# A change to a kernel

A Trainium2 kernel in raw Bass. Each change is traced through the code before it is run; then its result is given, and at the end why.

## The inputs

From the reference program:

~~~python
kernel_name = 'mk_adaln_d1_jaxref_r8_e7a46e'
~~~

The reference program's inputs, by name, type and shape:

~~~text
L0_attn_x: float32 [4, 512, 256]
L0_attn_wq: float32 [2048, 256]
L0_attn_wk: float32 [2048, 256]
L0_attn_wv: float32 [2048, 256]
L0_attn_wo: float32 [256, 2048]
L0_attn_q_norm_w: float32 [128]
L0_attn_k_norm_w: float32 [128]
L0_attn_rope_cos: float32 [256, 64]
L0_attn_rope_sin: float32 [256, 64]
L0_ffn_gate_weight: float32 [64, 256]
L0_ffn_Wg: float32 [64, 176, 256]
L0_ffn_Wu: float32 [64, 176, 256]
L0_ffn_Wd: float32 [64, 256, 176]
L0_ffn_Sg: float32 [352, 256]
L0_ffn_Su: float32 [352, 256]
L0_ffn_Sd: float32 [256, 352]
L0_c: float32 [4, 256]
L0_wmod: float32 [256, 1536]
~~~

## The kernel

This version passes the check below. Parts that the changes do not touch are left out, as marked.

~~~python
from contextlib import ExitStack
import concourse.bass as bass
from concourse import mybir
F32 = mybir.dt.float32
I32 = mybir.dt.int32
U32 = mybir.dt.uint32
F32R = mybir.dt.float32r
ALU = mybir.AluOpType
ACT = mybir.ActivationFunctionType
X = mybir.AxisListType.X
P = 128
B, T, D = 4, 512, 256
TT = T // P
NT = B * TT
NTOK = B * T
KC = D // P
H, DH = 16, 128
CAP = 50.0
E, M = 64, 176
MC = 88
MS = 352
K, NG, GS, TG = 6, 8, 8, 3
C = 96
MSC = [(0, 128), (128, 128), (256, 96)]
OFF = [0, 512, 1024, 896]
PW = 1536
EARLY = 4
RING = 8
ORING = 4
XR = 8
MR = 96
AHEAD = 7
SIDE = 12
STEPS = 58
RW = 322
TOK = D + E
NACC = 2
NACT = 5
SKIP = 8192.0
NOTOK = 4096
SPREAD = {9: (0, 3), 10: (3, 4), 11: (7, 4), 12: (11, 1), 13: (12, 4), 14: (16, 4), 15: (20, 4)}
def build(nc, x, wqkv, wo, qkw, cossin, ct, wmod, gate, sgu, sd, wgu, wd, out):
    with ExitStack() as ctx:
        def sb(name, shape, dt=F32):
            return ctx.enter_context(nc.sbuf_tensor(name, shape, dt))
        def sem(name):
            return ctx.enter_context(nc.semaphore(name))
        ps = ctx.enter_context(nc.psum_tensor("ps", [P, 8, 512], F32))
        h2_d = nc.dram_tensor("h2_rows", (NTOK, D), F32, kind="Internal").ap()
        buf_d = nc.dram_tensor("slot_rows", (E * C, RW), F32, kind="Internal").ap()
        h2t_d = nc.dram_tensor("h2_transposed", (B, P, KC * T), F32, kind="Internal").ap()
        acc_d = [nc.dram_tensor(f"acc{a}", (NTOK, D), F32, kind="Internal").ap() for a in range(NACC)]
        mod_d = nc.dram_tensor("mod_rows", (B, 4, D), F32, kind="Internal").ap()
        o95_d = nc.dram_tensor("last_rows", (E, D), F32, kind="Internal").ap()
        xs = sb("xs", [P, NT, D])
        rows = sb("rows", [P, B, 4, D])
        modt = sb("modt", [P, 4, B])
# ... lines 58 to 68 left out
        def part(n):
            v = arena2[:, at[0]:at[0] + n]
            at[0] += n
            return v
        hth = sb("hth", [P, KC, T], F32R)
        htl = sb("htl", [P, KC, T], F32R)
        wh = sb("wh", [P, KC, 3 * DH], F32R)
        wl = sb("wl", [P, KC, 3 * DH], F32R)
        xn = sb("xn", [P, TT, D])
# ... lines 78 to 92 left out
        wmods = part(KC * 6 * D).rearrange("p (k n) -> p k n", k=KC)
        mrow = part(4 * D)[0:B].rearrange("p (c d) -> p c d", c=4)
# ... lines 95 to 138 left out
        sc = sb("sc", [P, KC, B])
# ... lines 140 to 163 left out
        def gu_place(v):
            return v.rearrange("p (k m) -> p k m", k=KC)
        def wd_place(v):
            return v.rearrange("p (m d) -> p m d", m=2)
# ... lines 168 to 203 left out
        def cnt(b, n):
            return b * H + (n + 1)
        def head(n):
            return n % H if isinstance(n, int) else n
        def some(count):
            return not (isinstance(count, int) and count <= 0)
        def has_before(b):
            return not (isinstance(b, int) and b == 0)
        def is_last(b):
            return isinstance(b, int) and b == B - 1
        def ln1(b):
            return 0 if isinstance(b, int) and b == 0 else 2 * b - 1
        def ln2(b):
            return 2 * B - 1 if is_last(b) else 2 * b + 2
        def vslot(n):
            return n % 4
        SB = 4
        def sbank(b):
            return 6 if is_last(b) else SB
        @block.sync
        def _(sp):
            sp.dma_start(cts[:], ct).then_inc(s["ld_c"], 16)
            xr, nf = x.rearrange("(i p) d -> p i d", p=P), 3
            sp.dma_start(xs[:, 0:TT, :], xr[:, 0:TT, :]).then_inc(s["ld_x0"], 16)
            sp.dma_start(wmods[:, :, 0:2 * D], wmod[:, :, 0:2 * D]).then_inc(s["ld_wmod"], 16)
            sp.dma_start(wq[:, :, 0:nf, :], wqkv[:, :, 0:nf, :]).then_inc(s["ld_wq0"], 16)
            sp.dma_start(wmods[:, :, 2 * D:6 * D], wmod[:, :, 2 * D:6 * D]).then_inc(s["ld_wmod2"], 16)
            sp.dma_start(qkws[:], qkw).then_inc(s["ld_small"], 16)
            sp.dma_start(css[:], cossin).then_inc(s["ld_small"], 16)
# ... lines 233 to 246 left out
            sp.wait_ge(s["mrow_rdy"], 1)
            sp.dma_start(mod_d, mrow).then_inc(s["mrow_out"], 16)
            sp.wait_ge(s["mrow_out"], 16)
            sp.dma_start(rows[:].rearrange("p b c d -> p (b c d)"),
# ... lines 251 to 253 left out
            def batch_out(b):
                sp.wait_ge(s["hmod"], 2 * b + 2)
                sp.dma_start(h2_rows[:, bass.ds(b, 1)].squeeze(1), pay[:, :, 0:D]).then_inc(s["h2_out"], 16)
                sp.wait_ge(s["h2s_rdy"], b + 1)
                sp.dma_start(h2t_d[bass.ds(b, 1)].squeeze(0), h2s.rearrange("p k t -> p (k t)")).then_inc(s["h2t_out"], 16)
# ... lines 259 to 291 left out
            def gate_up(base, u):
                sp.wait_ge(s["gu_ps"], base + (u + 1))
                sp.dma_start(wgus[u % RING], wgu[bass.ds(base + (RING + u), 1)].squeeze(0)).then_inc(w_in[u % RING], 16)
            def last_row(base, u):
                sp.wait_ge(s["orow_rdy"], base + (u + 1))
                sp.dma_start(o95_d[bass.ds(base + u, 1)], orow[C - 1:C, u % ORING, :]).then_inc(o95s[u % ORING], 16)
            def down(base, u):
                sp.wait_ge(s["dn_ps"], base + (u + 1))
                sp.dma_start(wds[u % RING], wd[bass.ds(base + (RING + u), 1)].squeeze(0)).then_inc(w_in[u % RING], 16)
            def sp_period(base, u):
                first = isinstance(base, int) and base == 0
                last = isinstance(base, int) and base == E - XR
                if not last:
                    gate_up(base, u)
                if not (first and u < 2):
                    if not last or u < 2:
                        down(base, u - 2)
                    last_row(base, u - 2)
# ... lines 310 to 332 left out
        def _(pool):
            def hold(c):
                pool.tensor_tensor(holdp[:, c:c + 1], neghalf[:, 0:1], neghalf[:, 0:1], ALU.mult)
# ... lines 336 to 354 left out
            def ln_rstd(l):
                pool.wait_ge(s["aggr"], TT * (l + 1))
                hold(3)
                pool.tensor_scalar(rstd[:], mv[:, :, 1], 1e-5, None, ALU.add).then_inc(s["var_eps"], 1)
                pool.wait_ge(s["var_eps"], l + 1)
                pool.tensor_tensor(rstd[:], rstd[:], neghalf[:, 0:TT], ALU.pow).then_inc(s["rstd_rdy"], 1)
            def norms(b, n):
                pool.wait_ge(s["ss_rdy"], cnt(b, n))
                hold(2)
                pool.tensor_scalar(rtmp[:], ss[:], 1.0 / DH, 1e-6, ALU.mult, ALU.add).then_inc(s["r_tmp"], 1)
                pool.wait_ge(s["r_tmp"], cnt(b, n))
                pool.tensor_tensor(rn[:, bass.ds(head(n), 1), :].squeeze(1), rtmp[:], neghalf[:], ALU.pow).then_inc(s["r_rdy"], 1)
            def mask(b, n):
                pool.wait_ge(s["expd"], cnt(b, n))
                hold(0 if not isinstance(n, int) or n % 2 else 4)
                d = prob[:].rearrange("p (a c) -> p a c", a=3)[:, :, 0:P]
                pool.affine_select(out=d, in_=d, compare_op=ALU.is_ge, fill=0.0, base=0,
                                   pattern=[[0, 3], [1, P]], channel_multiplier=-1).then_inc(s["p_rdy"], 1)
                d = prob[:, OFF[3]:OFF[3] + P]
                pool.affine_select(out=d, in_=d, compare_op=ALU.is_ge, fill=0.0, base=0,
                                   pattern=[[1, P]], channel_multiplier=-1).then_inc(s["p_rdy"], 1)
            def table(ks):
                for i, k in ks:
                    pool.indirect_dma_start(buf_d, bass.IndirectOffsetOnAxis(ap=sloti[:, i * K + k:i * K + k + 1], axis=0),
                                            pay[:, i, :], None, bounds_check=E * C - 1, oob_is_err=False).then_inc(s["tabw"], 16)
            ik = [(i, k) for i in range(TT) for k in range(K)]
            def period(b, p):
# ... lines 382 to 419 left out
            pool.wait_ge(s["lrow_rdy"], 2)
            pool.indirect_dma_start(lrow[:, 0:D], None, h2_d, bass.IndirectOffsetOnAxis(ap=lidx[:, 0:1], axis=0),
                                    bounds_check=NTOK - 1, oob_is_err=False).then_inc(s["last_gat"], 16)
            for i in range(TT // 2, TT):
                pool.wait_ge(s["slot_rdy"], TT * (B - 1) + i + 1)
                table(ik[i * K:(i + 1) * K])
            for e in range(E):
                pool.wait_ge(xg_in[e % XR], 16 * (e // XR + 1))
                pool.wait_ge(s["orow_rdy"], e + 1)
                if e >= NACC:
                    pool.wait_ge(ys[e % NACC], 16 * (e // NACC))
                pool.indirect_dma_start(acc_d[e % NACC], bass.IndirectOffsetOnAxis(ap=xg[0:C, e % XR, TOK:TOK + 1].bitcast(I32), axis=0),
                                        orow[0:C, e % ORING, :], None, bounds_check=NTOK - 1, oob_is_err=False,
                                        compute_op=ALU.add).then_inc(ys[e % NACC], 16)
        @block.scalar
        def _(a):
            act_ = nc.scalar.activation
            a.wait_ge(s["ld_c"], 16)
            act_(sc[:], cts[:], ACT.Silu).then_inc(s["silu_c"], 1)
            a.wait_ge(s["silu_c"], 1)
            a.wait_ge(s["modt_ps"], 1)
            act_(modt[:].rearrange("p j b -> p (j b)"), ps[:, 0, 0:4 * B], ACT.Tanh).then_inc(s["modt_sb"], 1)
            a.wait_ge(s["modt_sb"], 1)
            act_(modt[:].rearrange("p j b -> p (j b)"), ps[:, 0, 0:4 * B], ACT.Copy).then_inc(s["modt_sb"], 1)
            def take(b, n):
                a.wait_ge(s["qkv_rdy"], cnt(b, n))
                if some(cnt(b, n - 1)):
                    a.wait_ge(s["ss_rdy"], cnt(b, n - 1))
                act_(sq, ps[:, 0:TT, 0:2 * DH].rearrange("p i (c d) -> p i c d", c=2), ACT.Square).then_inc(s["squared"], 1)
                act_(kr, ps[:, 0:TT, DH:2 * DH], ACT.Copy).then_inc(s["k_copied"], 1)
                dst = vx[:, bass.ds(vslot(n) * TT * (DH + 1), TT * (DH + 1))].rearrange("p (i d) -> p i d", i=TT)[:, :, 0:DH]
                a.wait_ge(s["ones_rdy"], 1)
                act_(dst, ps[:, 0:TT, 2 * DH:3 * DH], ACT.Copy).then_inc(s["v_copied"], 1)
            def h_high(b):
                if has_before(b):
                    a.wait_ge(s["qkv_rdy"], cnt(b - 1, H - 1))
                a.wait_ge(s["h_full"], KC * (b + 1))
                act_(hth[:], xn[:].rearrange("p i d -> p (i d)").rearrange("p (k t) -> p k t", k=KC), ACT.Copy).then_inc(s["h_high"], 1)
            def weights_high(b, n):
                if some(cnt(b, n - 1)):
                    a.wait_ge(s["qkv_rdy"], cnt(b, n - 1))
                act_(wh[:], wq[:, :, bass.ds(head(n), 1), :].squeeze(2), ACT.Copy).then_inc(s["wh_rdy"], 1)
            def cap(b, n):
                for q, (j, w) in ((1, (0, 512)), (2, (1, 384)), (2, (3, 128)), (3, (2, 256))):
                    a.wait_ge(s["s_rdy"], 3 * cnt(b, n) + (q - 3))
                    act_(prob[:, OFF[j]:OFF[j] + w], sflat[:, OFF[j]:OFF[j] + w], ACT.Tanh,
                         scale=rn[:, bass.ds(head(n), 1), TT + j:TT + j + 1].squeeze(1)).then_inc(s["capped"], 1)
            def exps(b, n):
                a.wait_ge(s["capped"], 4 * cnt(b, n))
                act_(prob[:, 0:1280], prob[:, 0:1280], ACT.Exp, scale=CAP).then_inc(s["expd"], 1)
            def out_t(b, n):
                a.wait_ge(s["ot_ps"], cnt(b, n))
                act_(ot, ps[:, 7, :], ACT.Copy).then_inc(s["ot_rdy"], 1)
            def qk_high(b, n):
                if some(cnt(b, n - 1)):
                    a.wait_ge(s["s_rdy"], 3 * cnt(b, n - 1))
                a.wait_ge(s["qt_ps"], cnt(b, n))
                act_(qth[:], ps[:, 2, :], ACT.Copy).then_inc(s["qth_rdy"], 1)
                a.wait_ge(s["kt_ps"], cnt(b, n))
                act_(kth[:], ps[:, 3, :], ACT.Copy, scale=g[:, bass.ds(head(n), 1)]).then_inc(s["kth_rdy"], 1)
            def h2_static(b):
                a.wait_ge(s["xt_ps"], ln2(b) + 1)
                act_(h2s, ps[:, sbank(b):sbank(b) + KC, :], ACT.Copy).then_inc(s["h2s_rdy"], 1)
            def route_exp(b):
                a.wait_ge(s["soft"], b + 1)
                for i in range(TT):
                    ins = act_(lg[:, i, :], ps[:, sbank(b), i * E:(i + 1) * E], ACT.Exp, bias=mx[:, i:i + 1], accum_out=rs[:, i:i + 1])
                ins.then_inc(s["rt_exp"], 1)
            def route_probs(b):
                a.wait_ge(s["sum_inv"], b + 1)
                for i in range(TT):
                    ins = act_(pay[:, i, D:TOK], lg[:, i, :], ACT.Copy, scale=rs[:, i:i + 1])
                ins.then_inc(s["probs"], 1)
            def period(b, p):
# ... lines 494 to 504 left out
                if not (is_last(b) and isinstance(p, int) and p >= H - 2):
                    take(b, p + 2)
                    if static and p == H - 3 and not is_last(b):
                        h_high(b + 1)
                    if not (is_last(b) and static and p == H - 3):
                        weights_high(b, p + 3)
# ... lines 511 to 515 left out
            weights_high(0, 0)
            h_high(0)
            take(0, 0)
            weights_high(0, 1)
# ... lines 520 to 535 left out
            def shared_silu(j):
                mw = MSC[j % 3][1]
                a.wait_ge(s["sg_ps"], j + 1)
                if j >= 2:
                    a.wait_ge(s["sa_rdy"], j - 1)
                act_(sg[0:mw, j % 2, :], ps[0:mw, 2 * (j % 2), :], ACT.Silu).then_inc(s["sg_act"], 1)
            shared_silu(0)
            shared_silu(1)
            out_t(B - 1, H - 1)
            shared_silu(2)
            shared_silu(3)
            act_(warm[:], neghalf[:, 0:1], ACT.Exp)
            h2_static(B - 1)
            route_exp(B - 1)
# ... lines 550 to 552 left out
            def e_xgt(e, base):
                a.wait_ge(s["tr1_ps"], base + e + 1)
                act_(xgt[:, e % 2], ps[:, 0, 0:KC * C].rearrange("p (k c) -> p k c", k=KC), ACT.Copy).then_inc(s["xgt_rdy"], 1)
            def e_silu(e, base):
                a.wait_ge(s["gu_ps"], base + e + 1)
                act_(gact[:, e % 2], ps[0:C, 1 + e % 2, 0:M], ACT.Silu).then_inc(s["gact_rdy"], 1)
            def e_orow(e, base):
                a.wait_ge(s["dn_ps"], base + e + 1)
                if isinstance(base, int):
                    if e >= ORING:
                        a.wait_ge(ys[e % NACC], 16 * ((e - ORING) // NACC + 1))
                        a.wait_ge(o95s[e % ORING], 16 * (e // ORING))
                else:
                    a.wait_ge(ys[e % NACC], (base + e - ORING + NACC - e % NACC) * (16 // NACC))
                    a.wait_ge(o95s[e % ORING], (base + e - e % ORING) * (16 // ORING))
                act_(orow[:, e % ORING, :], ps[0:C, 4 + e % 2, 0:D], ACT.Copy,
                     scale=xg[0:C, e % XR, bass.ds(D + (base + e), 1)]).then_inc(s["orow_rdy"], 1)
            def e_rows(e, base):
                n = e + XR - ORING
                if isinstance(base, int):
                    a.wait_ge(ys[e % NACC], 16 * ((base + e - ORING) // NACC + 1))
                else:
                    a.wait_ge(ys[e % NACC], (base + e - ORING + NACC - e % NACC) * (16 // NACC))
                a.dma_start(xg[0:C, n % XR, :], buf_d[bass.ds((base + n) * C, C), :]).then_inc(xg_in[n % XR], 16)
            def e_period(e, base):
                if e == 0 and isinstance(base, int):
                    e_xgt(0, 0)
                if not (isinstance(base, int) and base + e + 1 >= E):
                    e_xgt(e + 1, base)
                e_silu(e, base)
                if not (isinstance(base, int) and base + e < 2):
                    e_orow(e - 2, base) if e >= 2 or isinstance(base, int) else e_orow(e - 2 + XR, base - XR)
                if not isinstance(base, int) or ORING <= base + e < E - (XR - ORING):
                    e_rows(e, base)
# ... lines 587 to 596 left out
        def _(v):
            tt, ts, cp = nc.vector.tensor_tensor, nc.vector.tensor_scalar, nc.vector.tensor_copy
            def hold(c):
                nc.vector.memset(holdv[:, c:c + 1], 0.0)
            def ln_stats(l, b):
                for i in range(TT):
                    nc.vector.bn_stats(bst[:, i, :], xs[:, bass.ds(b * TT + i, 1), :].squeeze(1)).then_inc(s["stats"], 1)
                v.wait_ge(s["stats"], TT * (l + 1))
                hold(1)
                for i in range(TT):
                    nc.vector.bn_aggr(mv[:, i, :], bst[:, i, :]).then_inc(s["aggr"], 1)
            def ln_norm(l, b):
                v.wait_ge(s["aggr"], TT * (l + 1))
                v.wait_ge(s["rstd_rdy"], l + 1)
                for i in range(TT):
                    ts(xn[:, i, :], xs[:, bass.ds(b * TT + i, 1), :].squeeze(1), mv[:, i, 0:1], rstd[:, i:i + 1],
                       ALU.subtract, ALU.mult).then_inc(s["xn_rdy"], 1)
            def h_modulated(b):
                v.wait_ge(s["xt_ps"], ln1(b) + 1)
                for k in range(KC):
                    ts(full[:, k, :], ps[:, (SB if has_before(b) else 0) + k, :], modt[:, 2 + k, bass.ds(b, 1)], modt[:, k, bass.ds(b, 1)], ALU.mult, ALU.add).then_inc(s["h_full"], 1)
            full = xn[:].rearrange("p i d -> p (i d)").rearrange("p (k t) -> p k t", k=KC)
            def h_low(b):
                v.wait_ge(s["h_full"], KC * (b + 1))
                v.wait_ge(s["h_high"], b + 1)
                tt(htl[:], full, hth[:].bitcast(F32), ALU.subtract).then_inc(s["ht_rdy"], KC)
            def weights_low(b, n):
                v.wait_ge(s["wh_rdy"], cnt(b, n))
                tt(wl[:], wq[:, :, bass.ds(head(n), 1), :].squeeze(2), wh[:].bitcast(F32), ALU.subtract).then_inc(s["wl_rdy"], 1)
            def x_attended(b):
                v.wait_ge(s["y_added"], cnt(b, H - 1))
                tt(yacc, yacc, rows[:, bass.ds(b, 1), 0:1, :].squeeze(1).to_broadcast([P, TT, D]), ALU.mult).then_inc(s["x2_rdy"], 1)
                v.wait_ge(s["x2_rdy"], 2 * b + 1)
                xb = xs[:, bass.ds(b * TT, TT), :]
                tt(xb, xb, yacc, ALU.add).then_inc(s["x2_rdy"], 1)
                v.wait_ge(s["x2_rdy"], 2 * b + 2)
                hold(0)
            def h2_scaled(b):
                v.wait_ge(s["aggr"], TT * (ln2(b) + 1))
                hold(6)
                for i in range(TT):
                    nc.vector.scalar_tensor_tensor(out=xn[:, i, :], in0=xs[:, bass.ds(b * TT + i, 1), :].squeeze(1), scalar=mv[:, i, 0:1],
                                                   in1=rows[:, bass.ds(b, 1), 2:3, :].squeeze(1).squeeze(1), op0=ALU.subtract, op1=ALU.mult).then_inc(s["xn_rdy"], 1)
            def h2_modulated(b):
                v.wait_ge(s["xn_rdy"], TT * (ln2(b) + 1))
                v.wait_ge(s["rstd_rdy"], ln2(b) + 1)
                v.wait_ge(s["tables"], 16 * (1 + NACC))
                v.wait_ge(s["tab_free"], b + 1)
                hold(7)
                for i in range(TT):
                    ins = nc.vector.scalar_tensor_tensor(out=pay[:, i, 0:D], in0=xn[:, i, :], scalar=rstd[:, i:i + 1],
                                                         in1=rows[:, bass.ds(b, 1), 1:2, :].squeeze(1).squeeze(1), op0=ALU.mult, op1=ALU.add)
                ins.then_inc(s["hmod"], 2)
            v.wait_ge(s["silu_c"], 1)
            def rows_out():
                v.wait_ge(s["rows_ps"], 1)
                cp(mrow, ps[0:B, 4:6, :].rearrange("p a (u d) -> p (a u) d", d=D)).then_inc(s["rows_sb"], 1)
            def squares_sum(b, n):
                v.wait_ge(s["squared"], cnt(b, n))
                if some(cnt(b, n - 1)):
                    v.wait_ge(s["r_rdy"], cnt(b, n - 1))
                nc.vector.tensor_reduce(ss[:].rearrange("p (c i) -> p i c", c=2), sq, X, ALU.add).then_inc(s["ss_rdy"], 1)
            def q_scale(b, n):
                v.wait_ge(s["r_rdy"], cnt(b, n))
                v.wait_ge(s["v_copied"], cnt(b, n))
                tt(qn, ps[:, 0:TT, 0:DH], rn[:, bass.ds(head(n), 1), 0:TT].squeeze(1).unsqueeze(2).to_broadcast([P, TT, DH]), ALU.mult).then_inc(s["q_scaled"], 1)
            def qk_t(b, n):
                v.wait_ge(s["qth_rdy"], cnt(b, n))
                tt(qtl[:], ps[:, 2, :], qth[:].bitcast(F32), ALU.subtract).then_inc(s["qt_rdy"], 1)
                v.wait_ge(s["kth_rdy"], cnt(b, n))
                nc.vector.scalar_tensor_tensor(out=ktl[:], in0=ps[:, 3, :], scalar=g[:, bass.ds(head(n), 1)], in1=kth[:].bitcast(F32),
                                               op0=ALU.mult, op1=ALU.subtract).then_inc(s["kt_rdy"], 1)
            def y_add(b, n):
                v.wait_ge(s["y_rdy"], cnt(b, n))
                if isinstance(n, int) and n == 0:
                    cp(yacc, yps).then_inc(s["y_added"], 1)
                    return
                v.wait_ge(s["y_added"], cnt(b, n - 1))
                tt(yacc, yps, yacc, ALU.add).then_inc(s["y_added"], 1)
            def o_norm(b, n):
                v.wait_ge(s["o_rdy"], cnt(b, n))
                o3 = ps[:, 7, 0:3 * (DH + 1)].rearrange("p (i d) -> p i d", i=3)
                nc.vector.reciprocal(rden[:, 0:3], o3[:, :, DH]).then_inc(s["den_rdy"], 1)
                nc.vector.reciprocal(rden[:, 3:4], ps[:, 6, 256 + DH:257 + DH]).then_inc(s["den_rdy"], 1)
                v.wait_ge(s["den_rdy"], 2 * cnt(b, n))
                tt(on[:, 0:3, :], o3[:, :, 0:DH], rden[:, 0:3].unsqueeze(2).to_broadcast([P, 3, DH]), ALU.mult).then_inc(s["o_normed"], 1)
                ts(on[:, 3, :], ps[:, 6, 256:256 + DH], rden[:, 3:4], None, ALU.mult).then_inc(s["o_normed"], 1)
            def shared_mul(j):
                mw = MSC[j % 3][1]
                v.wait_ge(s["sg_act"], j + 1)
                if j >= NACT:
                    v.wait_ge(s["sdn_ps"], 2 * ((j - NACT) // 3 + 1))
                tt(acts[0:mw, j % NACT, :], ps[0:mw, 2 * (j % 2) + 1, :], sg[0:mw, j % 2, :], ALU.mult).then_inc(s["sa_rdy"], 1)
            rt = [0]
            def step(b, ins, wait=True):
                rt[0] += 1
                ins.then_inc(s["rt"], 1)
                if wait:
                    v.wait_ge(s["rt"], STEPS * b + rt[0])
            def e3(ap, n):
                return ap.unsqueeze(2).to_broadcast([P, TT, n])
            def max8(b, v8, src, keep):
                hold(2)
                for i in range(TT):
                    step(b, nc.vector.max(v8[:, i, :], src[:, i, :]), i == TT - 1)
                step(b, nc.vector.memset(v8[:, :, keep:8], -1.0))
            def taken(b, c, out, v8, src):
                hold(c)
                for i in range(TT):
                    step(b, nc.vector.match_replace(out[:, i, :], v8[:, i, :], src[:, i, :], -1.0), i == TT - 1)
            def route_soft(b):
                rt[0] = 0
                v.wait_ge(s["logit_ps"], b + 1)
                nc.vector.tensor_reduce(mx, ps[:, sbank(b), 0:TT * E].rearrange("p (i e) -> p i e", i=TT), X, ALU.max, negate=True).then_inc(s["soft"], 1)
            def route_groups(b):
                v.wait_ge(s["rt_exp"], b + 1)
                step(b, nc.vector.tensor_reduce(gsc.rearrange("p i n -> p (i n)"), lg.rearrange("p i (n c) -> p (i n) c", n=NG), X, ALU.max))
                nc.vector.reciprocal(rs, rs).then_inc(s["sum_inv"], 1)
                max8(b, g8, gsc, TG)
                taken(b, 4, gm, g8, gsc)
                step(b, nc.vector.scalar_tensor_tensor(out=tmp.rearrange("p i (n c) -> p (i n) c", n=NG),
                                                       in0=gm.rearrange("p i n -> p (i n)").unsqueeze(2).to_broadcast([P, TT * NG, GS]), scalar=0.0,
                                                       in1=lg.rearrange("p i (n c) -> p (i n) c", n=NG), op0=ALU.is_lt, op1=ALU.mult))
            def route_experts(b):
                max8(b, w8, tmp, K)
                taken(b, 5, left, w8, tmp)
                ts(selr[:], left, 0.0, None, ALU.is_lt).then_inc(s["sel_rdy"], 1)
            def route_counts(b):
                hold(3)
                for i in range(TT):
                    step(b, nc.vector.max_index(ei[:, i, :], w8[:, i, :], tmp[:, i, :]), i == TT - 1)
                step(b, cp(eif.rearrange("p (i k) -> p i k", i=TT), ei[:, :, 0:K]))
                step(b, cp(pay[:, :, TOK].bitcast(I32), iotat[:, bass.ds(b * TT, TT)]), False)
            def route_slots(b):
                v.wait_ge(s["sel_rdy"], b + 1)
                v.wait_ge(s["pos_rdy"], b + 1)
                posv = ps[:, sbank(b), 0:TT * E].rearrange("p (i e) -> p i e", e=E)
                step(b, ts(over, posv, float(C - 1), SKIP, ALU.is_ge, ALU.mult))
                tt(slotm, posv, iota96[:].unsqueeze(1).to_broadcast([P, TT, E]), ALU.add).then_inc(s["pos_used"], 1)
                v.wait_ge(s["pos_used"], b + 1)
                step(b, tt(slotm, over, slotm, ALU.add))
                v.wait_ge(s["tab_free"], b + 1)
                v.wait_ge(s["probs"], b + 1)
            def route_tile(b, i):
                for k in range(K):
                    ins = nc.vector.scalar_tensor_tensor(out=hit[:, k, :], in0=iotae[:], scalar=eif[:, i * K + k:i * K + k + 1], in1=slotm[:, i, :],
                                                         op0=ALU.is_equal, op1=ALU.mult, accum_out=slotf[:, i * K + k:i * K + k + 1])
                    step(b, ins, k == K - 1)
                cp(sloti[:, i * K:(i + 1) * K], slotf[:, i * K:(i + 1) * K]).then_inc(s["slot_rdy"], 1)
            def route_over(b):
                step(b, nc.vector.scalar_tensor_tensor(out=over, in0=over, scalar=1.0 / SKIP, in1=sel, op0=ALU.mult, op1=ALU.mult))
                step(b, tt(w95[:, bass.ds(b * TT, TT), :], over, pay[:, :, D:TOK], ALU.mult))
            def route_last(b):
                step(b, tt(tmp, sel, e3(iotat1[:, bass.ds(b * TT, TT)], E), ALU.mult))
                step(b, nc.vector.tensor_reduce(rmax, tmp.rearrange("p i e -> p e i"), X, ALU.max))
                tt(lastp, lastp, rmax, ALU.max).then_inc(s["lastp_upd"], 1)
                step(b, nc.vector.tensor_reduce(count, sel.rearrange("p i e -> p e i"), X, ALU.add))
                step(b, tt(carr[:], carr[:].bitcast(F32), count, ALU.add))
                v.wait_ge(s["lastp_upd"], b + 1)
            route = {4: route_soft, 5: route_groups, 6: route_experts, 7: route_counts, 8: route_slots}
            def rows_signed():
                v.wait_ge(s["rows_sb"], 1)
                ts(mrow[:, 2, :], mrow[:, 2, :], 1.0, None, ALU.add).then_inc(s["clamp"], 1)
                ts(sign, mrow[:, 0:4:3, :], 0.0, 2.0, ALU.is_ge, ALU.mult).then_inc(s["clamp"], 1)
                nc.vector.scalar_tensor_tensor(out=mrow[:, 0:4:3, :], in0=mrow[:, 0:4:3, :], scalar=-1.0, in1=mrow[:, 0:4:3, :],
                                               op0=ALU.mult, op1=ALU.max).then_inc(s["clamp"], 1)
            def rows_clamped():
                v.wait_ge(s["clamp"], 3)
                ts(mrow[:, 0:4:3, :], mrow[:, 0:4:3, :], 0.25, None, ALU.max).then_inc(s["clamp"], 1)
                v.wait_ge(s["clamp"], 4)
                nc.vector.scalar_tensor_tensor(out=mrow[:, 0:4:3, :], in0=sign, scalar=-1.0, in1=mrow[:, 0:4:3, :],
                                               op0=ALU.add, op1=ALU.mult).then_inc(s["mrow_rdy"], 1)
            def period(b, p):
                if not (is_last(b) and isinstance(p, int) and p == H - 1):
# ... lines 771 to 793 left out
                if isinstance(p, int) and not is_last(b):
                    if p == H - 4:
                        ln_stats(ln1(b + 1), b + 1)
                        ln_norm(ln1(b + 1), b + 1)
                    if p == H - 3:
                        h_modulated(b + 1)
                if not (is_last(b) and isinstance(p, int) and p >= H - 2):
                    squares_sum(b, p + 2)
                if some(cnt(b, p - 1)):
                    y_add(b, p - 1)
                o_norm(b, p)
                if is_last(b) and isinstance(p, int) and p == H - 1:
                    shared_mul(0)
                if not (is_last(b) and isinstance(p, int) and p >= H - 2):
                    q_scale(b, p + 2)
                    if isinstance(p, int) and p == H - 3 and not is_last(b):
                        h_low(b + 1)
                    if not (is_last(b) and isinstance(p, int) and p == H - 3):
                        weights_low(b, p + 3)
            v.wait_ge(s["ld_x0"], 16)
            ln_stats(0, 0)
            v.wait_ge(s["ld_small"], 32)
            tt(css[:].rearrange("p a h -> p (a h)"), css[:].rearrange("p a h -> p (a h)"), css[:].rearrange("p a h -> p (a h)"), ALU.mult).then_inc(s["g_rdy"], 1)
            tt(qkws[:, 0:1], qkws[:, 0:1], qkws[:, 1:2], ALU.mult).then_inc(s["g_rdy"], 1)
            v.wait_ge(s["g_rdy"], 2)
            tt(g[:], css[:, 0, :], css[:, 1, :], ALU.add).then_inc(s["g_rdy"], 1)
            v.wait_ge(s["g_rdy"], 3)
            ts(g[:], g[:], qkws[:, 0:1], DH ** -0.5 / CAP, ALU.mult, ALU.mult).then_inc(s["g_rdy"], 1)
            v.wait_ge(s["modt_sb"], 2)
            ts(modt[:, 2:4, :], modt[:, 2:4, :], 1.0, None, ALU.add).then_inc(s["modt_sb"], 1)
            v.wait_ge(s["g_rdy"], 4)
            v.wait_ge(s["modt_sb"], 3)
            ln_norm(0, 0)
            weights_low(0, 0)
            h_modulated(0)
            h_low(0)
            squares_sum(0, 0)
            q_scale(0, 0)
            weights_low(0, 1)
            rows_out()
            qk_t(0, 0)
            squares_sum(0, 1)
            q_scale(0, 1)
            weights_low(0, 2)
            v.wait_ge(s["consts"], 10)
            cp(trir[:], tri[:]).then_inc(s["pos_w"], 1)
            ts(onesr[:], tri[:], 0.0, 1.0, ALU.mult, ALU.add).then_inc(s["pos_w"], 1)
            v.wait_ge(s["ld_x"], 16)
            for p in range(2):
                period(0, p)
            with v.Fori(2, SIDE) as p:
                period(0, p)
            ts(carr[:], iotae[:], 0.0, None, ALU.mult).then_inc(s["carry"], 1)
            nc.vector.memset(lastp, 0.0).then_inc(s["carry"], 1)
            v.wait_ge(s["carry"], 2)
            v.wait_ge(s["rows_in"], 16)
            for b in range(B - 1):
                for p in range(SIDE, H):
                    period(b, p)
                for p in range(SIDE):
                    period(b + 1, p)
            for p in range(SIDE, H):
                period(B - 1, p)
            def x_most(b):
                v.wait_ge(s["y_added"], cnt(b, H - 2))
                xb = xs[:, b * TT:(b + 1) * TT, :]
                tt(yacc, yacc, rows[:, b, 0:1, :].to_broadcast([P, TT, D]), ALU.mult).then_inc(s["x2_rdy"], 1)
                v.wait_ge(s["x2_rdy"], 2 * b + 1)
                tt(xb, xb, yacc, ALU.add).then_inc(s["x2_rdy"], 1)
            def x_last(b):
                v.wait_ge(s["y_rdy"], cnt(b, H - 1))
                v.wait_ge(s["x2_rdy"], 2 * b + 2)
                xb = xs[:, b * TT:(b + 1) * TT, :]
                tt(yacc, yps, rows[:, b, 0:1, :].to_broadcast([P, TT, D]), ALU.mult).then_inc(s["y_added"], 1)
                v.wait_ge(s["y_added"], cnt(b, H - 1))
                tt(xb, xb, yacc, ALU.add).then_inc(s["x2_rdy"], 1)
                v.wait_ge(s["x2_rdy"], 2 * b + 3)
                hold(0)
            def shared_half(b, q):
                v.wait_ge(s["sdn_ps"], 2 * b + (q + 1))
                if b > 0:
                    v.wait_ge(s["x_shared"], b)
                tt(shr[:, 2 * q:2 * q + 2, :], ps[:, 4 + q, :].rearrange("p (i d) -> p i d", i=2),
                   rows[:, b, 3:4, :].to_broadcast([P, 2, D]), ALU.mult).then_inc(s["shr_rdy"], 1)
            def shared_res(b):
                v.wait_ge(s["shr_rdy"], 2 * b + 2)
                xb = xs[:, b * TT:(b + 1) * TT, :]
                tt(xb, xb, shr, ALU.add).then_inc(s["x_shared"], 1)
            def shared_add(b):
                shared_half(b, 0)
                shared_half(b, 1)
                shared_res(b)
# ... lines 886 to 912 left out
            v.wait_ge(s["last_in"], 1)
            ts(lastf, lastf, -1.0, 0.0, ALU.add, ALU.max).then_inc(s["last_in"], 1)
            v.wait_ge(s["last_in"], 2)
            cp(lidx[:], lastf).then_inc(s["lastp_rdy"], 1)
            shared_add(1)
            shared_mul(7)
            for q in range(4):
                v.wait_ge(s["w95_ps"], q + 1)
                cp(w95t[:, q * T:(q + 1) * T], ps[0:E, 6 + q % 2, :]).then_inc(s["w95_sb"], 1)
            shared_mul(8)
            shared_mul(9)
# ... lines 924 to 927 left out
            def e_mul(e, base):
                v.wait_ge(s["gact_rdy"], base + e + 1)
                v.wait_ge(s["gu_ps"], base + e + 1)
                tt(act[:, e % 2], ps[0:C, 1 + e % 2, M:2 * M], gact[:, e % 2], ALU.mult).then_inc(s["act_rdy"], 1)
            def e_act_t(e, base):
                v.wait_ge(s["tr2_ps"], base + e + 1)
                cp(actt[:, e % 2], ps[0:MC, 3, 0:2 * C].rearrange("p (m c) -> p m c", m=2)).then_inc(s["actt_rdy"], 1)
            def e_period(e, base):
                e_mul(e, base)
                if not (isinstance(base, int) and base + e < 1):
                    e_act_t(e - 1, base)
# ... lines 939 to 945 left out
            for b in range(B):
                sl = slice(b * TT, (b + 1) * TT)
                v.wait_ge(acc_in[b], 16 * NACC)
                tt(accs[0][:, sl], accs[0][:, sl], accs[1][:, sl], ALU.add).then_inc(s["cmb2"], 1)
                v.wait_ge(s["cmb2"], 3 * b + 1)
                v.wait_ge(s["cmb_ps"], b + 1)
                tt(accs[0][:, sl], ps[:, 2 * b:2 * b + 2, :].rearrange("p a (u d) -> p (a u) d", d=D), accs[0][:, sl], ALU.add).then_inc(s["cmb2"], 1)
                v.wait_ge(s["cmb2"], 3 * b + 2)
                tt(accs[0][:, sl], accs[0][:, sl], rows[:, b, 3:4, :].to_broadcast([P, TT, D]), ALU.mult).then_inc(s["cmb2"], 1)
                v.wait_ge(s["cmb2"], 3 * b + 3)
                tt(xs[:, sl], xs[:, sl], accs[0][:, sl], ALU.add).then_inc(s["cmb"], 1)
        @block.tensor
        def _(pe):
            mm = pe.matmul
            pe.wait_ge(s["ld_wmod"], 16)
            pe.wait_ge(s["silu_c"], 1)
            for j in range(4):
                for k in range(KC):
                    last = mm(ps[:, 0, j * B:(j + 1) * B], wmods[:, k, j * P:(j + 1) * P], sc[:, k, :], start=(k == 0), stop=(k == KC - 1))
            last.then_inc(s["modt_ps"], 1)
            def mod_rows():
                pe.wait_ge(s["ld_wmod2"], 16)
                for h in range(2):
                    for k in range(KC):
                        last = mm(ps[0:B, 4 + h, :], sc[:, k, :], wmods[:, k, 2 * D + h * T:2 * D + (h + 1) * T],
                                  start=(k == 0), stop=(k == KC - 1))
                last.then_inc(s["rows_ps"], 1)
            def xn_t(src, bank):
                for k in range(KC):
                    for i in range(TT):
                        last = pe.transpose(ps[:, bank + k, i * P:(i + 1) * P], src[:, i, k * P:(k + 1) * P], ident[:])
                last.then_inc(s["xt_ps"], 1)
            def qkv(b, n):
                before = cnt(b, n - 1)
                if some(before):
                    pe.wait_ge(s["v_copied"], before)
                    pe.wait_ge(s["q_scaled"], before)
                if isinstance(n, int) and n % H == 0:
                    pe.wait_ge(s["ht_rdy"], KC * (b + n // H + 1))
                pe.wait_ge(s["wl_rdy"], cnt(b, n))
                for i in range(TT):
                    if i == 2 and some(before):
                        pe.wait_ge(s["qt_rdy"], before)
                    if i == 3 and some(before):
                        pe.wait_ge(s["kt_rdy"], before)
                    for k in range(KC):
                        for m, (hp, wp) in enumerate(((hth, wh), (hth, wl), (htl, wh))):
                            last = mm(ps[:, i, 0:3 * DH], hp[:, k, i * P:(i + 1) * P], wp[:, k, :],
                                      start=(k == 0 and m == 0), stop=(k == KC - 1 and m == 2))
                last.then_inc(s["qkv_rdy"], 1)
            def qk_t(b, n):
                pe.wait_ge(s["q_scaled"], cnt(b, n))
                pe.wait_ge(s["v_copied"], cnt(b, n))
                for i in range(TT):
                    last = pe.transpose(ps[:, 2, i * P:(i + 1) * P], qn[:, i, :], ident[:])
                last.then_inc(s["qt_ps"], 1)
                for i in range(TT):
                    last = pe.transpose(ps[:, 3, i * P:(i + 1) * P], kr[:, i, :], ident[:])
                last.then_inc(s["kt_ps"], 1)
            def scores(b, n):
                pe.wait_ge(s["qt_rdy"], cnt(b, n))
                pe.wait_ge(s["kt_rdy"], cnt(b, n))
                if some(cnt(b, n - 2)):
                    pe.wait_ge(s["y_added"], cnt(b, n - 2))
                for j, w in ((0, 512), (1, 384), (3, 128), (2, 256)):
                    if j == 2 and some(cnt(b, n - 1)):
                        pe.wait_ge(s["o_normed"], 2 * cnt(b, n - 1))
                    for m, (kp, qp) in enumerate(((kth, qth), (kth, qtl), (ktl, qth))):
                        last = mm(sflat[:, OFF[j]:OFF[j] + w], kp[:, j * P:(j + 1) * P], qp[:, T - w:T], start=(m == 0), stop=(m == 2))
                    if j != 1:
                        last.then_inc(s["s_rdy"], 1)
            def o_t(b, n):
                pe.wait_ge(s["o_normed"], 2 * cnt(b, n))
                for i in range(TT):
                    last = pe.transpose(ps[:, 7, i * P:(i + 1) * P], on[:, i, :], ident[:])
                last.then_inc(s["ot_ps"], 1)
            def proj(b, n):
                pe.wait_ge(s["ot_rdy"], cnt(b, n))
                for i in range(TT):
                    last = mm(yps[:, i, :], ot[:, i * P:(i + 1) * P], wos[:, bass.ds(head(n), 1), :].squeeze(1), start=True, stop=True)
                last.then_inc(s["y_rdy"], 1)
            def pv(b, n):
                pe.wait_ge(s["p_rdy"], 2 * cnt(b, n))
                if some(cnt(b, n - 1)):
                    pe.wait_ge(s["ot_rdy"], cnt(b, n - 1))
                for i in range(TT):
                    o = ps[:, 7, i * (DH + 1):(i + 1) * (DH + 1)] if i < 3 else ps[:, 6, 256:257 + DH]
                    for j in range(i + 1):
                        c = OFF[j] + (i - j) * P
                        last = mm(o, prob[:, c:c + P], vx[:, bass.ds((vslot(n) * TT + j) * (DH + 1), DH + 1)],
                                  start=(j == 0), stop=(j == i))
                last.then_inc(s["o_rdy"], 1)
            pe.wait_ge(s["consts"], 4)
            def h1_t(b):
                pe.wait_ge(s["xn_rdy"], TT * (ln1(b) + 1))
                xn_t(xn, SB if has_before(b) else 0)
            def h2_t(b):
                pe.wait_ge(s["hmod"], 2 * b + 2)
                xn_t(pay, sbank(b))
            def router(b):
                pe.wait_ge(s["h2s_rdy"], b + 1)
                for i in range(TT):
                    for k in range(KC):
                        last = mm(ps[:, sbank(b), i * E:(i + 1) * E], h2s[:, k, i * P:(i + 1) * P], gates[:, k, :], start=(k == 0), stop=(k == KC - 1))
                last.then_inc(s["logit_ps"], 1)
            def positions(b):
                pe.wait_ge(s["sel_rdy"], b + 1)
                mm(ps[:, sbank(b), 0:TT * E], trir[:], selr[:].rearrange("p i e -> p (i e)"), start=True, stop=False)
                mm(ps[:, sbank(b), 0:TT * E], onesr[:], carr[:].unsqueeze(1).to_broadcast([P, TT, E]), start=False, stop=False)
                for i in range(TT - 1):
                    last = mm(ps[:, sbank(b), (i + 1) * E:TT * E], onesr[:], selr[:, i:i + 1, :].to_broadcast([P, TT - 1 - i, E]),
                              start=False, stop=(i == TT - 2))
                last.then_inc(s["pos_rdy"], 1)
            def shared_up(j):
                b, m = j // 3, j % 3
                m0, mw = MSC[m]
                if j >= 2:
                    pe.wait_ge(s["sa_rdy"], j - 1)
                for u in range(2):
                    for k in range(KC):
                        last = mm(ps[0:mw, 2 * (j % 2) + u, :], sgus[:, k, u, m0:m0 + mw], h2t[:, b, k, :], start=(k == 0), stop=(k == KC - 1))
                last.then_inc(s["sg_ps"], 1)
            def period(b, p):
# ... lines 1069 to 1074 left out
                if static and p in (3, 4, 8) and has_before(b) or static and p == H - 3 and not is_last(b):
                    pe.wait_ge(s["capped"], 4 * cnt(b, p))
                    if p == 3:
                        h2_t(b - 1)
                    elif p == 4:
                        router(b - 1)
                    elif p == 8:
                        positions(b - 1)
                    else:
# ... lines 1084 to 1086 left out
                        pe.wait_ge(s["ld_sh"], 32)
                    shared_up(p - (H - 2))
                if not (is_last(b) and static and p >= H - 2):
                    qkv(b, p + 2)
                if static and p == 3 and has_before(b):
                    pe.wait_ge(s["h2s_rdy"], b)
                if static and p == 4 and has_before(b):
                    pe.wait_ge(s["rt_exp"], b)
                if static and p == 8 and has_before(b):
                    pe.wait_ge(s["pos_used"], b)
                if static and p == H - 3 and not is_last(b):
                    pe.wait_ge(s["h_full"], KC * (b + 2))
                if some(cnt(b, p - 1)):
                    pe.wait_ge(s["capped"], 4 * cnt(b, p))
                    proj(b, p - 1)
                pv(b, p)
            h1_t(0)
            qkv(0, 0)
            mod_rows()
            qk_t(0, 0)
            qkv(0, 1)
            pe.wait_ge(s["rows_sb"], 1)
            pe.wait_ge(s["ld_wo"], 16)
            pe.wait_ge(s["ld_gate"], 16)
            for p in range(2):
                period(0, p)
            with pe.Fori(2, SIDE) as p:
                period(0, p)
            for b in range(B - 1):
                for p in range(SIDE, H):
                    period(b, p)
                for p in range(SIDE):
                    period(b + 1, p)
            for p in range(SIDE, H):
                period(B - 1, p)
            o_t(B - 1, H - 1)
            pe.wait_ge(s["y_added"], cnt(B - 1, H - 2))
            proj(B - 1, H - 1)
            def shared_down(b, qs=(0, 1)):
                pe.wait_ge(s["sa_rdy"], b * 3 + 3)
                if b > 0:
                    pe.wait_ge(s["shr_rdy"], 2 * b)
                for q in qs:
                    for i in range(2 * q, 2 * q + 2):
                        for m, (m0, mw) in enumerate(MSC):
                            last = mm(ps[:, 4 + q, (i % 2) * D:(i % 2 + 1) * D], acts[0:mw, (3 * b + m) % NACT, i * P:(i + 1) * P], sds[0:mw, m, :],
                                      start=(m == 0), stop=(m == 2))
                    last.then_inc(s["sdn_ps"], 1)
# ... lines 1135 to 1167 left out
            def tr1(e, base, use):
                pe.wait_ge(xg_in[e % XR], 16 * use)
                pe.wait_ge(s["xgt_rdy"], base + e)
                for k in range(KC):
                    last = pe.transpose(ps[:, 0, k * C:(k + 1) * C], xg[0:C, e % XR, k * P:(k + 1) * P], ident[0:C, 0:C])
                last.then_inc(s["tr1_ps"], 1)
            def gu(e, base, use):
                pe.wait_ge(s["xgt_rdy"], base + e + 1)
                pe.wait_ge(w_in[e % RING], 32 * use)
                for k in range(KC):
                    last = mm(ps[0:C, 1 + e % 2, 0:2 * M], xgt[:, e % 2, k, :], wgus[e % RING][:, k, :], start=(k == 0), stop=(k == KC - 1))
                last.then_inc(s["gu_ps"], 1)
            def tr2(e, base):
                pe.wait_ge(s["act_rdy"], base + e + 1)
                pe.wait_ge(s["actt_rdy"], base + e)
                for m in range(2):
                    last = pe.transpose(ps[0:MC, 3, m * C:(m + 1) * C], act[:, e % 2, m * MC:(m + 1) * MC], ident[0:C, 0:C])
                last.then_inc(s["tr2_ps"], 1)
            def down(e, base):
                pe.wait_ge(s["actt_rdy"], base + e + 1)
                if not (isinstance(base, int) and base + e < 2):
                    pe.wait_ge(s["orow_rdy"], base + e - 1)
                for m in range(2):
                    last = mm(ps[0:C, 4 + e % 2, 0:D], actt[:, e % 2, m, :], wds[e % RING][0:MC, m, :], start=(m == 0), stop=(m == 1))
                last.then_inc(s["dn_ps"], 1)
            def period(e, base, r):
                static = isinstance(base, int)
                if not (static and base + e + 1 >= E):
                    tr1(e + 1, base, r + 1 if e + 1 < XR else r + 2)
                gu(e, base, (XR // RING) * r + (e // RING + 1))
                if not (static and base + e < 1):
                    tr2(e + XR - 1, base - XR) if e < 1 else tr2(e - 1, base)
                if not (static and base + e < 2):
                    down(e + XR - 2, base - XR) if e < 2 else down(e - 2, base)
# ... lines 1202 to 1219 left out
def kernel(**inputs):
# ... lines 1221 to 1223 left out
    def a(name):
        return np.asarray(inputs[name])
    def headw(name):
        return a(name).reshape(H, DH, D).transpose(2, 0, 1)
# ... lines 1228 to 1247 left out
    for name, v in arrays.items():
        feed[f"in_{name}"] = c(v)
        args.append(nc.dram_tensor(f"in_{name}", v.shape, F32, kind="ExternalInput").ap())
    args.append(nc.dram_tensor("out_0", (NTOK, D), F32, kind="ExternalOutput").ap())
# ... lines 1252 to 1255 left out
~~~

## The check

Each version is built for the chip and then run in the instruction-level simulator with its race detector on. The run must end, and the outputs must be finite and agree with the reference within bounds. A version can fail by a data race, a semaphore race, a deadlock, NaN or inf, wrong values, a read of memory that it has not written, or a refusal by the build. The simulator fills memory that was never written with NaN and refuses most reads of bytes that still belong to an earlier tile. The race detector takes semaphore waits and drains, with what follows from them, as order. Queue order serves between TensorE's matmuls and transposes, except in the row-tile case below; on another engine it does not order a compute instruction's write after an earlier compute instruction's read, whatever the distance. It also counts as data races, when nothing orders them, two engines on one PSUM bank and 32-partition quadrant, reads included; two matmuls from different row tiles of one tiling mode into one bank and quadrant; and two Pool instructions in which different Q7 cores both read or both write the same 16 partitions, the cores being counted from each operand's start partition. A wait on an engine's compute instruction covers its earlier compute instructions. Most reads of SBUF or PSUM bytes last written under another tensor's name are refused, padding included.

## Change 1, to the kernel above

~~~diff
--- before.py
+++ after.py
@@ -453,8 +453,9 @@
             def h_high(b):
                 if has_before(b):
                     a.wait_ge(s["qkv_rdy"], cnt(b - 1, H - 1))
-                a.wait_ge(s["h_full"], KC * (b + 1))
-                act_(hth[:], xn[:].rearrange("p i d -> p (i d)").rearrange("p (k t) -> p k t", k=KC), ACT.Copy).then_inc(s["h_high"], 1)
+                for k in range(KC):
+                    a.wait_ge(s["h_full"], KC * b + k + 1)
+                    act_(hth[:, k, :], xn[:].rearrange("p i d -> p (i d)").rearrange("p (k t) -> p k t", k=KC)[:, k, :], ACT.Copy).then_inc(s["h_high"], 1)
             def weights_high(b, n):
                 if some(cnt(b, n - 1)):
                     a.wait_ge(s["qkv_rdy"], cnt(b, n - 1))
@@ -617,9 +618,9 @@
                     ts(full[:, k, :], ps[:, (SB if has_before(b) else 0) + k, :], modt[:, 2 + k, bass.ds(b, 1)], modt[:, k, bass.ds(b, 1)], ALU.mult, ALU.add).then_inc(s["h_full"], 1)
             full = xn[:].rearrange("p i d -> p (i d)").rearrange("p (k t) -> p k t", k=KC)
             def h_low(b):
-                v.wait_ge(s["h_full"], KC * (b + 1))
-                v.wait_ge(s["h_high"], b + 1)
-                tt(htl[:], full, hth[:].bitcast(F32), ALU.subtract).then_inc(s["ht_rdy"], KC)
+                for k in range(KC):
+                    v.wait_ge(s["h_high"], KC * b + k + 1)
+                    tt(htl[:, k, :], full[:, k, :], hth[:, k, :].bitcast(F32), ALU.subtract).then_inc(s["ht_rdy"], 1)
             def weights_low(b, n):
                 v.wait_ge(s["wh_rdy"], cnt(b, n))
                 tt(wl[:], wq[:, :, bass.ds(head(n), 1), :].squeeze(2), wh[:].bitcast(F32), ALU.subtract).then_inc(s["wl_rdy"], 1)
@@ -650,7 +651,7 @@
             v.wait_ge(s["silu_c"], 1)
             def rows_out():
                 v.wait_ge(s["rows_ps"], 1)
-                cp(mrow, ps[0:B, 4:6, :].rearrange("p a (u d) -> p (a u) d", d=D)).then_inc(s["rows_sb"], 1)
+                cp(mrow, ps[0:B, 6:8, :].rearrange("p a (u d) -> p (a u) d", d=D)).then_inc(s["rows_sb"], 1)
             def squares_sum(b, n):
                 v.wait_ge(s["squared"], cnt(b, n))
                 if some(cnt(b, n - 1)):
@@ -812,6 +813,13 @@
                         weights_low(b, p + 3)
             v.wait_ge(s["ld_x0"], 16)
             ln_stats(0, 0)
+            ln_norm(0, 0)
+            v.wait_ge(s["modt_sb"], 2)
+            ts(modt[:, 2:4, :], modt[:, 2:4, :], 1.0, None, ALU.add).then_inc(s["modt_sb"], 1)
+            weights_low(0, 0)
+            v.wait_ge(s["modt_sb"], 3)
+            h_modulated(0)
+            h_low(0)
             v.wait_ge(s["ld_small"], 32)
             tt(css[:].rearrange("p a h -> p (a h)"), css[:].rearrange("p a h -> p (a h)"), css[:].rearrange("p a h -> p (a h)"), ALU.mult).then_inc(s["g_rdy"], 1)
             tt(qkws[:, 0:1], qkws[:, 0:1], qkws[:, 1:2], ALU.mult).then_inc(s["g_rdy"], 1)
@@ -819,20 +827,13 @@
             tt(g[:], css[:, 0, :], css[:, 1, :], ALU.add).then_inc(s["g_rdy"], 1)
             v.wait_ge(s["g_rdy"], 3)
             ts(g[:], g[:], qkws[:, 0:1], DH ** -0.5 / CAP, ALU.mult, ALU.mult).then_inc(s["g_rdy"], 1)
-            v.wait_ge(s["modt_sb"], 2)
-            ts(modt[:, 2:4, :], modt[:, 2:4, :], 1.0, None, ALU.add).then_inc(s["modt_sb"], 1)
             v.wait_ge(s["g_rdy"], 4)
-            v.wait_ge(s["modt_sb"], 3)
-            ln_norm(0, 0)
-            weights_low(0, 0)
-            h_modulated(0)
-            h_low(0)
             squares_sum(0, 0)
             q_scale(0, 0)
             weights_low(0, 1)
-            rows_out()
             qk_t(0, 0)
             squares_sum(0, 1)
+            rows_out()
             q_scale(0, 1)
             weights_low(0, 2)
             v.wait_ge(s["consts"], 10)
@@ -967,7 +968,7 @@
                 pe.wait_ge(s["ld_wmod2"], 16)
                 for h in range(2):
                     for k in range(KC):
-                        last = mm(ps[0:B, 4 + h, :], sc[:, k, :], wmods[:, k, 2 * D + h * T:2 * D + (h + 1) * T],
+                        last = mm(ps[0:B, 6 + h, :], sc[:, k, :], wmods[:, k, 2 * D + h * T:2 * D + (h + 1) * T],
                                   start=(k == 0), stop=(k == KC - 1))
                 last.then_inc(s["rows_ps"], 1)
             def xn_t(src, bank):
@@ -1010,6 +1011,8 @@
                 for j, w in ((0, 512), (1, 384), (3, 128), (2, 256)):
                     if j == 2 and some(cnt(b, n - 1)):
                         pe.wait_ge(s["o_normed"], 2 * cnt(b, n - 1))
+                    elif j == 2:
+                        pe.wait_ge(s["rows_sb"], 1)
                     for m, (kp, qp) in enumerate(((kth, qth), (kth, qtl), (ktl, qth))):
                         last = mm(sflat[:, OFF[j]:OFF[j] + w], kp[:, j * P:(j + 1) * P], qp[:, T - w:T], start=(m == 0), stop=(m == 2))
                     if j != 1:
@@ -1102,10 +1105,9 @@
                 pv(b, p)
             h1_t(0)
             qkv(0, 0)
-            mod_rows()
             qk_t(0, 0)
             qkv(0, 1)
-            pe.wait_ge(s["rows_sb"], 1)
+            mod_rows()
             pe.wait_ge(s["ld_wo"], 16)
             pe.wait_ge(s["ld_gate"], 16)
             for p in range(2):
~~~

### Trace

1. The diff in order.
 - `h_high`: one ScalarE copy becomes KC = 2, over `hth[:, k, :]`, waits `h_full` at KC*b+k+1, `h_high` now +2 per batch.
 - `h_low`: one subtract becomes two over `htl[:, k, :]`, waits `h_high` at KC*b+k+1, `ht_rdy` +1 each; the direct `h_full` wait goes.
 - `rows_out`: reads PSUM banks 6 and 7 instead of 4 and 5.
 - VectorE start: `ln_norm(0, 0)`, the modt add, `weights_low(0, 0)`, `h_modulated(0)` and `h_low(0)` move ahead of the `ld_small` and `g` work.
 - `ln_norm(0, 0)` now precedes `v.wait_ge(s["modt_sb"], 2)`.
 - `rows_out()` moves after `squares_sum(0, 1)`.
 - `mod_rows`: writes banks 6 and 7.
 - `scores`: `elif j == 2` waits `rows_sb` at 1 where there is no previous head.
 - TensorE start: `mod_rows()` moves after `qkv(0, 1)`; the standing wait on `rows_sb` goes.

2. Do the split counts agree? For b = 0, `h_modulated` raises `h_full` to 1 then 2. ScalarE waits 1, copies k = 0, `h_high` = 1; waits 2, copies k = 1, `h_high` = 2. VectorE waits 1 and 2, and `ht_rdy` reaches 2. For b = 1 the waits are 3 and 4; for b = 3 they are 7 and 8. TensorE waits `ht_rdy` at `KC * (b + n // H + 1)`, which is 2 for the first head and 8 for the last batch. Every increment of `h_high` comes from one engine in sequence. The counts agree.

3. Does dropping VectorE's `h_full` wait expose a read of `full`? `h_high` at KC*b+k+1 is raised by a copy that itself waited for `h_full` at the same number, so the write of `full[:, k, :]` is covered by what follows from the wait. The overwrite of `htl` for b > 0 is after `qkv_rdy` at `cnt(b - 1, H - 1)`, which ScalarE waited for before its first copy. Both close. Slices [P, 512] in SBUF are ordinary operands for these engines.

4. Does the new startup order stall? VectorE: `ln_norm` needs `aggr` 4 and `rstd_rdy` 1, the latter from Pool's `ln_rstd`. Then `modt_sb` 2 comes from ScalarE after `modt_ps` 1. `weights_low(0, 0)` needs `wh_rdy` 1, from `weights_high(0, 0)`, which stands before `h_high(0)` on ScalarE. `h_modulated(0)` needs `xt_ps` 1, from `h1_t(0)`. No printed cycle. The Pool call sites of `ln_rstd(0)` are left out.

5. The moved block loses an order: which accesses relied on `modt_sb` coming before `ln_norm`? The small matmuls write `ps[:, 0, j * B:(j + 1) * B]`, that is bank 0, columns 0 to 15, then `last.then_inc(s["modt_ps"], 1)`. ScalarE waits `modt_ps` 1 and reads `ps[:, 0, 0:4 * B]` twice: Tanh raising `modt_sb` to 1, then, after a wait for that, Copy raising it to 2. The next TensorE writer of bank 0 is `h1_t(0)`: `xn_t(xn, SB if has_before(b) else 0)` with b = 0, so the bank is 0 + k. The k = 0, i = 0 transpose writes `ps[:, 0, 0:128]`, covering columns 0 to 15.

6. What orders that transpose after ScalarE's two reads? TensorE's waits from the small matmuls to it are `pe.wait_ge(s["consts"], 4)` and `pe.wait_ge(s["xn_rdy"], TT * (ln1(b) + 1))`, which is 4. Before the change, `xn_rdy` was raised by a `ln_norm` standing after `v.wait_ge(s["modt_sb"], 2)` and 3, so `xn_rdy` 4 implied that both reads had ended. Now VectorE reaches `ln_norm(0, 0)` having waited only `silu_c` 1, `ld_x0` 16, `stats` 4, `aggr` 4 and `rstd_rdy` 1. `silu_c` is raised before ScalarE waits `modt_ps`. `ln_rstd` waits `aggr` and its own `var_eps`. None carries `modt_sb`.

7. Could another route close it? The `consts` producers and the Pool call of `ln_rstd(0)` are in left-out lines, so a hidden wait cannot be excluded; nothing printed ties them to `modt_sb`. `xn_rdy` is raised only by VectorE in the printed lines. The moved `v.wait_ge(s["modt_sb"], 2)` comes after the increments and cannot order them. TensorE's own order covers matmul before transpose but not another engine's read. The Trainium skill's page on PSUM states that TensorE writing and ScalarE reading one bank and quadrant at once is a collision, with wrong data read. The pair is unordered on the same bytes as well as on the same bank.

8. Do the new banks for `mod_rows` hold? `mod_rows` writes partitions 0 to 3 of banks 6 and 7 after `qkv(0, 1)`, waiting `ld_wmod2` 16. `rows_out` reads them after `rows_ps` 1. Bank 7's first printed later writer is `pv(0, 0)`, which needs `p_rdy` 2 and so the completed scores. The printed uses place columns 256 and up of bank 6 in `pv`, and the j = 2 scores start at `OFF[2]` = 1024 of `sflat`. The definition of `sflat` is left out, but its 1536 columns fit banks 4 to 6, so j = 2 falls in bank 6, and `elif j == 2` waits `rows_sb` 1 for head 0. Scores j = 0, 1 and 3 stay below column 1024 and need no such wait. This closes under that layout.

9. Does `rows_out` in its new place deadlock? TensorE's `qkv(0, 1)` needs `qt_rdy` 1 and `kt_rdy` 1, raised by VectorE's `qk_t(0, 0)`, now before `rows_out`. `squares_sum(0, 1)` needs `squared` 2 after `qkv_rdy` 2. `mod_rows` then raises `rows_ps` and VectorE goes on to `q_scale(0, 1)`. No cycle.

10. Does `h_modulated(0)` read modt before the add? It stands after `v.wait_ge(s["modt_sb"], 3)`. `g` is first needed by ScalarE's `qk_high`; VectorE still waits `g_rdy` 4 before `squares_sum(0, 0)`, whose result leads to `r_rdy` and `q_scaled`, ahead of the transposes. This closes.

11. The split copies, counts and new row banks hold. The one finding is at the very start: the transposes of `h1_t(0)` into bank 0 have no printed order after ScalarE's reads of `ps[:, 0, 0:4 * B]`. A detector working from waits should report it on any schedule, ahead of any effect on values. The forecast is a data race, with only a left-out Pool dependency able to prevent it.

Verdict before the run: it fails with a data race (chance of passing: 7 in 100).

### Result

The version failed with a data race.

~~~text
PsumBankConflict: PSUM bank conflict (core 0): Activation READ(ps) and the earlier PE WRITE(ps) both use PSUM bank 0, partitions 0-31, and nothing orders them: the earlier instruction is PE instruction #12 and engine Activation is only synchronized with PE instructions through #8.
Prior Instruction I-5632 :  PE Matmult out=[dt.float32@ps_set+384:[[4096, 128], [1, 128]]] in=[dt.float32@ident_set:[[128, 128], [1, 128]], dt.float32@xn_set+768:[[1024, 128], [1, 128]]] start_tensor_calc=True stop_tensor_calc=True is_transpose=True tile_size=(128, 128) tile_position=(0, 0) 
Current Instruction I-1705 : ACT Activation wait:S[modt_ps]>=1 out=[dt.float32@modt_set:[[16, 128], [1, 16]]] in=[dt.float32@ps_set:[[4096, 128], [1, 16]], 0, 1, 0] func=ActivationFunctionType.Tanh  update:S[modt_sb]++1
~~~

## Trying a fix

Step 6 found this fault. PE #12 is the fourth transpose of `h1_t(0)`, at `ps_set+384`; #8 is the last small matmul, which raises `modt_ps`. Activation's Tanh read waits only for that. The transposes need `modt_sb` at 2, after both reads.

~~~diff
--- before.py
+++ after.py
@@ -1104,4 +1104,5 @@
                     proj(b, p - 1)
                 pv(b, p)
+            pe.wait_ge(s["modt_sb"], 2)
             h1_t(0)
             qkv(0, 0)
~~~

The new wait puts every transpose into bank 0 after both ScalarE reads. They need only `modt_ps`, raised earlier by TensorE, so no cycle appears. VectorE's third increment of `modt_sb` follows its own wait for 2, hence the counted increments. The moved order of `ln_norm` stays. The remaining risk is a second fault in the later `mod_rows`, through the left-out `sflat` layout or arena placements. Chance of passing: 85 in 100.

The patched version passed the check.

The run confirms that `pe.wait_ge(s["modt_sb"], 2)` cures the fault (not run on a chip). The bank 1 transposes need no such wait, so their overlap with ScalarE's reads is given up too. Moving VectorE's wait ahead of `ln_norm(0, 0)` would take back part of the change. "They need only `modt_ps`" is false: ScalarE also waits `ld_c` and `silu_c`, and the Copy waits `modt_sb` 1. None makes a cycle.

## Why change 1 failed

In the passing kernel, `ln_norm(0, 0)` stood after `v.wait_ge(s["modt_sb"], 2)`, so `xn_rdy` at 4 implied that both reads had ended. By the printed code, the Copy read lost that protection along with the Tanh read.

The bank rule is stated by the check and by the Trainium skill's page on PSUM. On a chip the result can be wrong (not run).

The trace in hindsight. The forecast was right. Step 6 decided it, and step 5 named the bank and both reads. Step 7 left open a hidden wait through `consts` or the Pool call of `ln_rstd(0)`; the message settles it, since it says that nothing orders the two. Step 8 rested on the left-out layout of `sflat`. The patched version's pass leaves no fault reported in the split copies or in the move of the rows to banks 6 and 7.

To carry over. When a block moves ahead of a wait, list what its increments used to imply for other engines, and check each PSUM bank or other buffer that is reused behind those increments for a conflicting access that had been covered only through that wait.
